# A change to a kernel

A Trainium2 kernel in raw Bass. Each change is traced through the code before it is run; then its result is given, and at the end why.

## The inputs

From the reference program:

~~~python
kernel_name = 'mk_seq_preln_d2_jaxref_r8_4f5690'
~~~

The reference program's inputs, by name, type and shape:

~~~text
L0_attn_x: float32 [4, 512, 256]
L0_attn_Wq: float32 [256, 256]
L0_attn_bq: float32 [256]
L0_attn_Wk: float32 [256, 256]
L0_attn_bk: float32 [256]
L0_attn_Wv: float32 [256, 256]
L0_attn_bv: float32 [256]
L0_attn_Wo: float32 [256, 256]
L0_attn_bo: float32 [256]
L0_ffn_router_w: float32 [256, 64]
L0_ffn_router_bias: float32 [64]
L0_ffn_wg: float32 [64, 256, 64]
L0_ffn_wu: float32 [64, 256, 64]
L0_ffn_wd: float32 [64, 64, 256]
L0_ffn_swg: float32 [2, 256, 256]
L0_ffn_swu: float32 [2, 256, 256]
L0_ffn_swd: float32 [2, 256, 256]
L1_attn_gamma: float32 [256]
L1_attn_beta: float32 [256]
L1_attn_W1: float32 [128, 256]
L1_attn_b1: float32 [128]
L1_attn_W2: float32 [64, 128]
L1_attn_b2: float32 [64]
L1_attn_W3: float32 [1, 64]
L1_attn_b3: float32 [1]
L1_attn_Wqkv: float32 [192, 256]
L1_attn_bqkv: float32 [192]
L1_attn_Wout: float32 [256, 64]
L1_attn_bout: float32 [256]
L1_ffn_weight: float32 [256, 256]
L1_ffn_scale_weight: float32 [256]
L1_ffn_bias: float32 [256]
~~~

## The kernel

This version passes the check below. Parts that the changes do not touch are left out, as marked.

~~~python
from contextlib import ExitStack
import concourse.bass as bass
from concourse import mybir
F32 = mybir.dt.float32
BF16 = mybir.dt.bfloat16
ALU = mybir.AluOpType
ACT = mybir.ActivationFunctionType
AX = mybir.AxisListType
P = 128
B, S, D = 4, 512, 256
N = B * S
TB = S // P
TILES = N // P
C = D // P
# ... lines 15 to 19 left out
HEADS1, HD1, KW = 32, 2, 64
G = HEADS1 // 4
KEEP = int(S * 0.1)
GONE = -3.0e38
OFF = float(2.0 ** 126)
# ... lines 25 to 32 left out
def pause(eng, k):
    eng.sem_inc(k.passed, 1)
# ... lines 35 to 38 left out
def everyone(ap):
    return ap.partition_broadcast(P)
class Kernel:
    def __init__(self, nc, ctx, ins, out):
        self.nc, self.ctx, self.i, self.out = nc, ctx, ins, out
    def sem(self, name):
        return self.ctx.enter_context(self.nc.semaphore(name))
# ... lines 46 to 50 left out
        def _(sp):
            for t in range(4):
                sp.dma_start(k.x[:, 4 * t:4 * t + 4, :],
                             k.i["L0_attn_x"].rearrange("b (t p) d -> b p t d", p=P)[t]).then_inc(x_in, 16)
            sp.wait_ge(x_in, 64)
        @block.gpsimd
        def _(pool):
            pool.memset(k.ident[:, :], 0.0).then_inc(ident_step, 1)
            pool.memset(k.identb[:, :], 0.0).then_inc(ident_step, 1)
            pool.wait_ge(ident_step, 2)
            for m in (k.ident, k.identb):
                pool.affine_select(out=m[:, :], in_=m[:, :], compare_op=ALU.not_equal, fill=1.0, base=0,
                                   pattern=[[-1, P]], channel_multiplier=1).then_inc(ident_step, 1)
            pool.wait_ge(ident_step, 4)
def row_statistics(k, tag, src):
    nc = k.nc
    tile_done, step, root = k.sem(tag + "_tile_done"), k.sem(tag + "_step"), k.sem(tag + "_root")
    with ExitStack() as local:
        def sb(name, shape, dt=F32):
            return local.enter_context(nc.sbuf_tensor(tag + name, shape, dt))
        stats = sb("stats", [P, TILES, 6])
        half, spread, var, std, r0, r1 = (sb(n, [P, TILES]) for n in ("half", "spread", "var", "std", "r0", "r1"))
        block = local.enter_context(nc.Block())
# ... lines 74 to 103 left out
        def _(act):
            act.wait_ge(step, 7)
            act.activation(std[:, :], var[:, :], ACT.Sqrt).then_inc(root, 1)
# ... lines 107 to 114 left out
def first_attention(k):
    nc = k.nc
    i = k.i
    UNITS = HEADS0 * TB
    loaded = k.sem("a0_loaded")
    normed, turned, xt_ready = k.sem("a0_normed"), k.sem("a0_turned"), k.sem("a0_xt_ready")
    qk_done, qk_ready, v_done, v_ready = (k.sem("a0_" + n) for n in ("qk_done", "qk_ready", "v_done", "v_ready"))
    scored, peak, exped, inverse, weighted, wt_done, wt_ready = (
        k.sem("a0_" + n) for n in ("scored", "peak", "exped", "inverse", "weighted", "wt_done", "wt_ready"))
    mixed, mixed_ready, out_done, out_step = (k.sem("a0_" + n) for n in ("mixed", "mixed_ready", "out_done", "out_step"))
    with ExitStack() as local:
        def sb(name, shape, dt=F32):
            return local.enter_context(nc.sbuf_tensor("a0" + name, shape, dt))
# ... lines 128 to 134 left out
        negpeak, total, inv = (sb(n, [P, UNITS]) for n in ("negpeak", "total", "inv"))
# ... lines 136 to 138 left out
        tmp = sb("tmp", [P, 2, S])
        bank = local.enter_context(nc.psum_tensor("a0bank", [P, 8, 512], F32))
        xflat = k.x[:, :, :].rearrange("p t d -> p (t d)")
        block = local.enter_context(nc.Block())
        @block.sync
        def _(sp):
            sp.dma_start(wq[:, :, :], chunked(i["L0_attn_Wq"])).then_inc(loaded, 16)
            sp.dma_start(wk[:, :, :], chunked(i["L0_attn_Wk"])).then_inc(loaded, 16)
            sp.dma_start(wv[:, :, :], chunked(i["L0_attn_Wv"])).then_inc(loaded, 16)
            sp.dma_start(wo[:, :, :], i["L0_attn_Wo"].rearrange("(c p) n -> p c n", p=P)).then_inc(loaded, 16)
            for m in range(2):
                sp.dma_start(bq[:, m:m + 1], column(i["L0_attn_bq"][m * P:(m + 1) * P])).then_inc(loaded, 16)
                sp.dma_start(bk[:, m:m + 1], column(i["L0_attn_bk"][m * P:(m + 1) * P])).then_inc(loaded, 16)
            sp.dma_start(bv[:, :], everyone(i["L0_attn_bv"])).then_inc(loaded, 16)
            sp.dma_start(bo[:, :], everyone(i["L0_attn_bo"])).then_inc(loaded, 16)
# ... lines 154 to 160 left out
        def _(ve):
            ve.wait_ge(loaded, LOADED)
            with ve.Fori(0, B) as b:
# ... lines 164 to 185 left out
                for h in range(2):
                    at = b * (TB * D) + h * S
# ... lines 188 to 203 left out
        def _(act):
            act.wait_ge(loaded, LOADED)
            with act.Fori(0, B) as b:
# ... lines 207 to 214 left out
                for u in range(UNITS):
# ... lines 216 to 218 left out
                    act.activation(w[:, u % 2, :], bank[:, 2 + u % 2, :], ACT.Exp, bias=negpeak[:, u:u + 1],
                                   scale=0.5, accum_out=total[:, u:u + 1]).then_inc(exped, 1)
# ... lines 221 to 284 left out
def router(k):
    nc, i = k.nc, k.i
    loaded, set_up = k.sem("r_loaded"), k.sem("r_set_up")
    normed, turned, xt_ready = k.sem("r_normed"), k.sem("r_turned"), k.sem("r_xt_ready")
    logit_done, logit_ready, logit_turned = k.sem("r_logit_done"), k.sem("r_logit_ready"), k.sem("r_logit_turned")
    step, exped, comb_turned, comb_ready, stored = (k.sem("r_" + n) for n in (
        "step", "exped", "comb_turned", "comb_ready", "stored"))
    PAD = EXPERTS + 8
    with ExitStack() as local:
        def sb(name, shape, dt=F32):
            return local.enter_context(nc.sbuf_tensor("r" + name, shape, dt))
# ... lines 296 to 301 left out
        negpeak, total, inv = sb("negpeak", [P, TB]), sb("total", [P, TB]), sb("inv", [P, TB])
# ... lines 303 to 306 left out
        bank = local.enter_context(nc.psum_tensor("rbank", [P, 8, 512], F32))
        block = local.enter_context(nc.Block())
# ... lines 309 to 322 left out
        def _(pool):
            pool.memset(cap[:, 0:TOPK], -GONE).then_inc(set_up, 1)
            pool.memset(cap[:, TOPK:8], GONE).then_inc(set_up, 1)
            pool.memset(ones[:, :], 1.0).then_inc(set_up, 1)
# ... lines 327 to 412 left out
def experts(k):
    nc, i = k.nc, k.i
    H = N // 2
    R = 4
# ... lines 417 to 421 left out
    with ExitStack() as local:
        def sb(name, shape, dt=F32):
            return local.enter_context(nc.sbuf_tensor("e" + name, shape, dt))
# ... lines 425 to 434 left out
        block = local.enter_context(nc.Block())
# ... lines 436 to 442 left out
        def fetch(sp, tile, r, use, half, shared=None):
# ... lines 444 to 463 left out
        def _(sp):
            with sp.Fori(0, 2) as half:
                with sp.Fori(0, EXPERTS // 2 // R) as m:
                    for r in range(R):
                        fetch(sp, m * R + r, r, half * (2 * HT) + m * (2 * R) + 2 * r + 2, half)
                for r in range(R):
                    t = EXPERTS // 2 + r
                    fetch(sp, t, r, half * (2 * HT) + 2 * t + 2, half, shared=r)
# ... lines 472 to 507 left out
        def _(act):
            with act.Fori(0, 2 * HT) as t:
                for q in range(2):
                    act.wait_ge(hidden_done, t * 4 + 2 * q + 1)
                    act.wait_ge(scaled, t * 2 + q + 1)
                    act.activation(sg[:, q, :], gu[:, 2 * q, :], ACT.Silu).then_inc(gated, 1)
        @block.vector
        def _(ve):
            ve.sem_inc(scaled, 2)
            with ve.Fori(0, 2) as half:
# ... lines 518 to 533 left out
                for z in range(4):
                    at = half * (N // 2 // P * D) + z * 512
# ... lines 536 to 541 left out
def turn_weights_once(k):
    nc, i = k.nc, k.i
    loaded, scaled, turned, ready = (k.sem("w_" + n) for n in ("loaded", "scaled", "turned", "ready"))
    with ExitStack() as local:
        def sb(name, shape, dt=F32):
            return local.enter_context(nc.sbuf_tensor("w" + name, shape, dt))
# ... lines 548 to 550 left out
        wfs, scale = sb("wfs", [P, C, D]), sb("scale", [P, C])
        bank = local.enter_context(nc.psum_tensor("wbank", [P, 8, 512], F32))
        block = local.enter_context(nc.Block())
        wqkv = i["L1_attn_Wqkv"]
        @block.sync
        def _(sp):
            sp.dma_start(w1[:, :], i["L1_attn_W1"]).then_inc(loaded, 16)
            sp.dma_start(w2[:, :], i["L1_attn_W2"]).then_inc(loaded, 16)
            sp.dma_start(wqk[:, :], wqkv[0:P, :]).then_inc(loaded, 16)
            sp.dma_start(wv[:, :], wqkv[P:P + KW, :]).then_inc(loaded, 16)
            sp.dma_start(wout[:, :, :], i["L1_attn_Wout"].rearrange("(o p) n -> p o n", p=P)).then_inc(loaded, 16)
            sp.dma_start(wf[:, :, :], i["L1_ffn_weight"].rearrange("(o p) n -> p o n", p=P)).then_inc(loaded, 16)
            for o in range(2):
                sp.dma_start(scale[:, o:o + 1],
                             column(i["L1_ffn_scale_weight"][o * P:(o + 1) * P])).then_inc(loaded, 16)
        @block.vector
        def _(ve):
            ve.wait_ge(loaded, 128)
            for o in range(2):
                ve.tensor_scalar(wfs[:, o, :], wf[:, o, :], scale[:, o:o + 1], None, ALU.mult).then_inc(scaled, 1)
# ... lines 571 to 582 left out
        def _(pe):
            pe.wait_ge(loaded, 128)
            pe.wait_ge(scaled, 2)
            for dst, src, rows in turns():
                mm = pe.transpose(dst, src, k.ident[0:rows, 0:rows])
            mm.then_inc(turned, 1)
        @block.scalar
        def _(act):
# ... lines 591 to 593 left out
            for z in range(2):
                for c in range(C):
                    for d in range(HD1):
                        at = z * KW
# ... lines 598 to 606 left out
def keep_normalised(k):
    nc = k.nc
    normed, added = k.sem("y_normed"), k.sem("y_added")
    with nc.Block() as block:
        @block.vector
        def _(ve):
            xf, yf = (a[:, :, :].rearrange("p t d -> p (t d)") for a in (k.x, k.y))
            with ve.Fori(0, TILES) as t:
                at = bass.ds(t * D, D)
                ve.tensor_scalar(yf[:, at], xf[:, at], k.mean[:, bass.ds(t, 1)], k.rstd[:, bass.ds(t, 1)],
                                 ALU.subtract, ALU.mult).then_inc(normed, 1)
            with ve.Fori(0, TILES // 2) as t:
                at = bass.ds(t * 2 * D, 2 * D)
# ... lines 620 to 622 left out
def second_projections(k):
    nc, i = k.nc, k.i
    loaded, filled, wiped = k.sem("p_loaded"), k.sem("p_filled"), k.sem("p_wiped")
    normed, turned, xt_ready = k.sem("p_normed"), k.sem("p_turned"), k.sem("p_xt_ready")
# ... lines 627 to 629 left out
    with ExitStack() as local:
        def sb(name, shape, dt=F32):
            return local.enter_context(nc.sbuf_tensor("p" + name, shape, dt))
# ... lines 633 to 639 left out
        bank = local.enter_context(nc.psum_tensor("pbank", [P, 8, 512], F32))
        block = local.enter_context(nc.Block())
        scratch = (k.q_dram, k.k_dram)
        @block.sync
        def _(sp):
# ... lines 645 to 647 left out
            for z in range(2):
                byhead = i["L1_attn_bqkv"][z * KW:(z + 1) * KW].rearrange("(g c d a) -> c d g a", g=G, c=4, a=1)
                for c in range(4):
                    for d in range(HD1):
                        at = (c * HD1 + d) * G
# ... lines 653 to 659 left out
            with sp.Fori(0, B) as b:
                for z in range(2):
                    sp.wait_ge(parted, b * 8 + 4 * z + 4)
                    pause(sp, k)
                    for c in range(4):
                        at = 32 * c + ROW0
# ... lines 666 to 671 left out
        def _(pool):
            pool.memset(fill[:, 0, :], 0.0).then_inc(filled, 1)
            pool.memset(fill[:, 1, :], 1.0).then_inc(filled, 1)
# ... lines 675 to 703 left out
        def _(act):
            act.wait_ge(loaded, 16 * 20)
            with act.Fori(0, B) as b:
                for c in range(C):
                    act.wait_ge(turned, b * C + c + 1)
                    act.activation(xt[:, c, :], bank[:, c, :], ACT.Identity, bias=beta[:, c:c + 1],
                                   scale=gamma[:, c:c + 1]).then_inc(xt_ready, 1)
# ... lines 711 to 715 left out
        def _(pe):
            with pe.Fori(0, B) as b:
                pe.wait_ge(normed, b * TB + TB)
                for c in range(C):
                    for j in range(TB):
                        mm = transpose_features(pe, k, bank[:, c, :], rows, j, c)
                    mm.then_inc(turned, 1)
# ... lines 723 to 726 left out
                for z in range(2):
                    for c in range(C):
                        mm = pe.matmul(bank[0:KW, 4 + z, :], k.wqkvt[:, c, z * KW:(z + 1) * KW], xt[:, c, :],
                                       start=c == 0, stop=c == C - 1)
                    mm.then_inc(qk_done, 1)
                for j in range(TB):
                    for c in range(C):
                        mm = pe.matmul(bank[:, 3, j * KW:(j + 1) * KW], xt[:, c, j * P:(j + 1) * P],
                                       k.wqkvt[:, c, 2 * KW:3 * KW], start=c == 0, stop=c == C - 1)
# ... lines 736 to 739 left out
STEP_I = 8
STEPS = P // STEP_I
def pairwise(k):
    nc, i = k.nc, k.i
    ROUNDS = -(-KEEP // 8)
    assert ROUNDS == STEPS // 2 - 1
    R = 4
    PER = 3 * ROUNDS + 2
    AHEAD1 = 2 * R
    AHEAD2 = 2
    AHEAD3 = R
# ... lines 751 to 756 stand in the diff
        w3, b2, b3 = sb("w3", [P, 1]), sb("b2", [P, 1]), sb("b3", [P, 1])
        bands = sb("bands", [P, STEPS * 34])
        top = sb("top", [P, 2])
        window = sb("window", [P, R, 32])
        shift = sb("shift", [P, R, 4, 2])
        unit1 = sb("unit1", [P, R, STEP_I, S])
        unit2 = sb("unit2", [P, 2, 4, S])
        offdiag = sb("offdiag", [P, TB, S])
# ... lines 765 to 770 stand in the diff
        plus = k.hplus[:, :].rearrange("p (n c x) -> p n c x", c=4, x=32)
        maskf = k.mask[:, :, :].rearrange("p t s -> p (t s)")
        capf = cap[:, :, :].rearrange("p r e -> p (r e)")
        offf = offdiag[:, :, :].rearrange("p t s -> p (t s)")
        @block.sync
        def _(sp):
            for z in range(2):
                sp.dma_start(w3[z * KW:(z + 1) * KW, :], i["L1_attn_W3"].rearrange("o (g a) -> (o g) a", a=1)).then_inc(loaded, 16)
                sp.dma_start(b2[z * KW:(z + 1) * KW, :], column(i["L1_attn_b2"])).then_inc(loaded, 16)
            sp.dma_start(b3[:, :], everyone(i["L1_attn_b3"])).then_inc(loaded, 16)
        @block.gpsimd
        def _(pool):
# ... lines 783 to 785 left out
            pool.memset(cap[:, :, :], -GONE).then_inc(made, 1)
            pool.memset(sim[:, :], 0.0).then_inc(set_up, 1)
            pool.wait_ge(made, 4)
            pool.memset(cap[:, ROUNDS - 1, KEEP - 8 * (ROUNDS - 1):8], GONE).then_inc(made, 1)
            for q, n, base in ((0, 1, (TB - 1) * P), (1, TB - 1, 0)):
                part = offdiag[:, q:q + n, :]
                pool.affine_select(out=part, in_=part, compare_op=ALU.not_equal, fill=0.0,
# ... lines 793 to 799 left out
            pool.tensor_scalar(bands[:, :].rearrange("p (r x) -> p r x", x=34)[:, :, 0:2],
                               top[:, :].unsqueeze(1).broadcast_to([P, STEPS, 2]), w3[:, 0:1], None,
                               ALU.mult).then_inc(set_up, 1)
            pool.wait_ge(set_up, 2)
            with pool.Fori(0, TILES) as n:
                with pool.Fori(0, STEPS // R) as m:
                    for u in range(R):
# ... lines 807 to 809 left out
                        pool.tensor_copy(shift[:, u, :, :].unsqueeze(1),
                                         plus[:, bass.ds(n, 1), :, bass.ds(m * (2 * R) + 2 * u, 2)]).then_inc(shifted, 1)
                        pool.wait_ge(summed, t + 1)
                        pause(pool, k)
                        pool.tensor_copy(window[:, u, :],
                                         bands[:, bass.ds(m * (32 * R) + 32 * u, 32)]).then_inc(windowed, 1)
        def first_layer(ve, b, t, u, extra=None):
# ... lines 817 to 819 left out
            for j in range(STEP_I):
                ve.tensor_scalar(unit1[:, u, j, :], k.hneg[:, bass.ds(b * S, S)],
                                 shift[:, u, j // 2, j % 2:j % 2 + 1], 0.0, ALU.add, ALU.max).then_inc(units, 1)
                if extra and j in extra:
                    extra[j]()
        def search_round(ve, r, done):
            def top8():
                ve.wait_ge(search, done)
                pause(ve, k)
                ve.max(best[:, :], work[:, :]).then_inc(search, 1)
            def capped():
                ve.wait_ge(search, done + 1)
                ve.tensor_tensor(cut[:, :], best[:, :], capf[:, bass.ds(r * 8, 8)], ALU.min).then_inc(search, 1)
            def taken():
                ve.wait_ge(search, done + 2)
                pause(ve, k)
                ve.match_replace(work[:, :], cut[:, :], work[:, :], GONE).then_inc(search, 1)
            return top8, capped, taken
        def begin_search(ve, n, q):
            ve.wait_ge(sim_out, n + 1)
            ve.wait_ge(search, n * PER + 1)
            pause(ve, k)
            ve.tensor_tensor(work[:, :], sim[:, :], offf[:, bass.ds(q * S, S)], ALU.mult).then_inc(search, 1)
        def end_search(ve, n):
            ve.wait_ge(search, n * PER + PER)
# ... lines 845 to 850 stand in the diff
            ve.sem_inc(search, 1)
            ve.wait_ge(set_up, 2)
            with ve.Fori(0, B) as b:
                with ve.Fori(0, TB) as q:
                    n = b * TB + q
                    t0, s0 = n * STEPS, n * PER + 2
# ... lines 857 to 862 left out
                    with ve.Fori(0, STEPS // R - 1) as m:
# ... lines 864 to 868 left out
            begin_search(ve, TILES, 0)
            for r in range(ROUNDS):
                for part in search_round(ve, r, TILES * PER + 2 + 3 * r):
# ... lines 872 to 881 stand in the diff
                    for v in range(2):
                        t = n * STEPS + m * 2 + v
                        for h in range(2):
                            act.wait_ge(products, t * 2 + h + 1 + AHEAD1)
                            act.wait_ge(summed, t + (AHEAD3 - 1))
                            act.activation(unit2[:, v, 2 * h:2 * h + 2, :], pre[:, h, :, :], ACT.Relu,
                                           bias=b2[:, 0:1]).then_inc(hidden, 1)
# ... lines 889 to 894 stand in the diff
                pe.wait_ge(hidden, t * 2 + h + 1)
                for c in range(2 * h, 2 * h + 2):
                    for s in range(2):
                        mm = pe.matmul(pre[s * KW:(s + 1) * KW, h, c % 2, :], k.w2t[:, :], unit1[:, u, 2 * c + s, :],
                                       start=True, stop=True)
                mm.then_inc(products, 1)
        def third_layer(pe, n, t, u, first=False):
            pe.wait_ge(windowed, t + 1)
            pe.wait_ge(hidden, t * 2 + 2 + AHEAD2)
            if first:
                pe.wait_ge(sim_out, n + 1)
            for c in range(4):
# ... lines 907 to 950 stand in the diff
        neg = sb("neg", [P, TB, 4])
# ... lines 952 to 975 stand in the diff
                    sp.wait_ge(masked, b * (8 * G) + 8 * g + 8)
                    pause(sp, k)
                    u = g % R
                    sp.dma_start(qs[:, u, :], qd[:, g * S:(g + 1) * S]).then_inc(q_in[u], 16)
                    sp.dma_start(ks[:, u, :], kd[:, g * S:(g + 1) * S]).then_inc(k_in[u], 16)
        @block.gpsimd
        def _(pool):
            pool.memset(peak_parts[:, :, :, :], 0.0).then_inc(set_up, 1)
            pool.memset(vg[:, :, :, :, :], 0.0).then_inc(set_up, 1)
            pool.wait_ge(set_up, 2)
            pool.memset(vg[:, :, :, :, 2:3], 1.0).then_inc(set_up, 1)
            vt = k.v[:, :, :].rearrange("p t (g c d) -> p t g c d", c=4, d=2)
            with pool.Fori(0, B) as b:
                for g in range(G):
                    pool.wait_ge(mixed, b * G + g + 1)
# ... lines 991 to 1000 stand in the diff
            pe.matmul(s1[:, n % 2, :], qs[32 * c:32 * c + 32, g % R, q * P:(q + 1) * P],
                      ks[32 * c:32 * c + 32, g % R, :], start=True, stop=True).then_inc(scored, 1)
        def turn_peaks(pe, it):
            pe.wait_ge(split, it * SPLIT + SPLIT + 1)
            pause(pe, k)
# ... lines 1006 to 1037 stand in the diff
            pe.sem_inc(mixed, 2)
# ... lines 1039 to 1111 stand in the diff
            ve.wait_ge(peak, it * U + U + 2)
            ve.wait_ge(peaks_turned, it + 1)
            ve.tensor_scalar(neg[:, :, :], peaks[:, :, :], -1.0, None, ALU.mult).then_inc(split, n.up())
            ve.wait_ge(split, n.now())
# ... lines 1116 to 1120 left out
            ve.wait_ge(split, n.now())
            ve.tensor_tensor(part(2), rest[:, :, :], part(1), ALU.subtract).then_inc(split, n.up())
            assert n.n == SPLIT
        def add_peaks(ve, it, g):
# ... lines 1125 to 1171 stand in the diff
        "loaded", "normed", "turned", "xt_ready", "done", "step"))
    stored = [k.sem(f"f_stored{z}") for z in range(2)]
    with ExitStack() as local:
        def sb(name, shape, dt=F32):
            return local.enter_context(nc.sbuf_tensor("f" + name, shape, dt))
        bias = sb("bias", [P, D])
        rows, xt = sb("rows", [P, 2, TB, D]), sb("xt", [P, 2, C, S])
        tmp = sb("tmp", [P, 2, TB, D])
        bank = local.enter_context(nc.psum_tensor("fbank", [P, 2, 4, 512], F32))
        xf = k.x[:, :, :].rearrange("p t d -> p (t d)")
        outs = k.out.rearrange("b (t p) d -> p b t d", p=P)
        block = local.enter_context(nc.Block())
        @block.sync
        def _(sp):
            sp.dma_start(bias[:, :], everyone(i["L1_ffn_bias"])).then_inc(loaded, 16)
            for b in range(B):
                sp.wait_ge(step, 4 * b + 4)
                sp.dma_start(outs[:, b, :, :], tmp[:, b % 2, :, :]).then_inc(stored[b % 2], 16)
            for z in range(2):
                sp.wait_ge(stored[z], 16 * B // 2)
        @block.vector
        def _(ve):
            ve.wait_ge(loaded, 16)
            for b in range(B + 1):
                if b < B:
                    if b >= 2:
                        ve.wait_ge(turned, 2 * b - 2)
                    for j in range(TB):
                        normalise_tile(ve, k, k.x, rows[:, b % 2, :, :], b, j).then_inc(normed, 1)
                if b:
# ... lines 1202 to 1205 left out
                    for h in range(2):
                        part = tmp[:, a % 2, 2 * h:2 * h + 2, :]
                        ve.tensor_tensor(part, bank[:, a % 2, 2 + h, :].rearrange("p (t n) -> p t n", t=2),
                                         bias[:, :].unsqueeze(1).broadcast_to([P, 2, D]), ALU.add).then_inc(step, 1)
                    ve.wait_ge(step, 4 * a + 2)
                    for h in range(2):
                        part = tmp[:, a % 2, 2 * h:2 * h + 2, :]
                        ve.tensor_tensor(part, part, k.x[:, a * TB + 2 * h:a * TB + 2 * h + 2, :],
                                         ALU.add).then_inc(step, 1)
        @block.scalar
        def _(act):
            for b in range(B):
                for c in range(C):
                    act.wait_ge(turned, b * C + c + 1)
                    if b >= 2:
                        act.wait_ge(done, b - 1)
                    act.activation(xt[:, b % 2, c, :], bank[:, b % 2, c, :], ACT.Copy).then_inc(xt_ready, 1)
        @block.tensor
        def _(pe):
            for b in range(B):
# ... lines 1226 to 1229 left out
                for c in range(C):
                    for j in range(TB):
                        mm = transpose_features(pe, k, bank[:, b % 2, c, :], rows[:, b % 2, :, :], j, c)
                    mm.then_inc(turned, 1)
# ... lines 1234 to 1239 left out
def build(nc, ins, out):
    with ExitStack() as ctx:
        k = Kernel(nc, ctx, ins, out)
        def sb(name, shape, dt=F32, of=ctx):
            return of.enter_context(nc.sbuf_tensor(name, shape, dt))
        k.x = sb("x", [P, TILES, D])
        k.ident, k.identb = sb("ident", [P, P]), sb("identb", [P, P], BF16)
        k.mean, k.rstd = sb("mean", [P, TILES]), sb("rstd", [P, TILES])
        k.passed = k.sem("passed")
# ... lines 1249 to 1252 left out
        with ExitStack() as local:
# ... lines 1254 to 1257 left out
        k.w1t, k.wqkvt, k.w2t = sb("w1t", [P, C, P]), sb("wqkvt", [P, C, 3 * KW]), sb("w2t", [P, KW])
        k.woutt, k.wft = sb("woutt", [KW, D]), sb("wft", [P, C, D])
        k.q_dram = nc.dram_tensor("q_parts", (B, P, G, S), BF16, kind="Internal").ap()
# ... lines 1261 to 1266 stand in the diff
            k.hneg, k.hplus = sb("hneg", [P, N], of=local), sb("hplus", [P, N], of=local)
            with ExitStack() as inner:
                k.y = sb("y", [P, TILES, D], of=inner)
                keep_normalised(k)
                row_statistics(k, "ln3", k.y)
# ... lines 1272 to 1277 stand in the diff
          "L0_attn_Wo", "L0_attn_bo", "L0_ffn_router_w", "L0_ffn_router_bias", "L0_ffn_wg", "L0_ffn_wu",
          "L0_ffn_wd", "L0_ffn_swg", "L0_ffn_swu", "L0_ffn_swd", "L1_attn_gamma", "L1_attn_beta", "L1_attn_W1",
          "L1_attn_b1", "L1_attn_W2", "L1_attn_b2", "L1_attn_W3", "L1_attn_b3", "L1_attn_Wqkv", "L1_attn_bqkv",
          "L1_attn_Wout", "L1_attn_bout", "L1_ffn_weight", "L1_ffn_scale_weight", "L1_ffn_bias"]
def kernel(**inputs):
# ... lines 1283 to 1291 left out
    out = nc.dram_tensor("out", (B, S, D), F32, kind="ExternalOutput").ap()
    build(nc, aps, out)
    return run_bass_kernel_spmd(nc, [arrays], core_ids=[0]).results[0]["out"]
~~~

## The check

Each version is built for the chip and then run in the instruction-level simulator with its race detector on. The run must end, and the outputs must be finite and agree with the reference within bounds. A version can fail by a data race, a semaphore race, a deadlock, NaN or inf, wrong values, a read of memory that it has not written, or a refusal by the build. The simulator fills memory that was never written with NaN and refuses most reads of bytes that still belong to an earlier tile.

## Change 1, to the kernel above

~~~diff
--- before.py
+++ after.py
@@ -751,6 +751,7 @@
     loaded, set_up, made = k.sem("s_loaded"), k.sem("s_set_up"), k.sem("s_made")
     shifted, windowed, units, products, hidden, summed, sim_out, search = (k.sem("s_" + n) for n in (
         "shifted", "windowed", "units", "products", "hidden", "summed", "sim_out", "search"))
+    mask_made, mask_turned, mask_kept = k.sem("s_mask_made"), k.sem("s_mask_turned"), k.sem("s_mask_kept")
     with ExitStack() as local:
         def sb(name, shape, dt=F32):
             return local.enter_context(nc.sbuf_tensor("s" + name, shape, dt))
@@ -765,6 +766,8 @@
         sim, work = sb("sim", [P, S]), sb("work", [P, S])
         best, cut = sb("best", [P, 8]), sb("cut", [P, 8])
         cap = sb("cap", [P, ROUNDS, 8])
+        mask_now = sb("mask_now", [P, S], BF16)
+        turned = local.enter_context(nc.psum_tensor("sturned", [P, 1024], BF16))
         pre = local.enter_context(nc.psum_tensor("spre", [P, 2, 2, 512], F32))
         simp = local.enter_context(nc.psum_tensor("ssims", [P, 512], F32))
         block = local.enter_context(nc.Block())
@@ -845,6 +848,8 @@
             pause(ve, k)
             ve.tensor_scalar(maskf[:, bass.ds(n * S, S)], work[:, :], GONE, -OFF, ALU.not_equal,
                              ALU.mult).then_inc(search, 1)
+            ve.wait_ge(mask_turned, n + 1)
+            ve.tensor_scalar(mask_now[:, :], work[:, :], GONE, -OFF, ALU.not_equal, ALU.mult).then_inc(mask_made, 1)
         @block.vector
         def _(ve):
             ve.sem_inc(units, R * STEP_I)
@@ -872,10 +877,16 @@
                     part()
             end_search(ve, TILES)
             ve.wait_ge(search, (TILES + 1) * PER + 1)
+            ve.wait_ge(mask_made, TILES + 1)
+        mask_tf = k.mask_t[:, :, :, :].rearrange("p t j s -> p (t j s)")
+        def keep_mask(act, n):
+            act.wait_ge(mask_turned, n + 2)
+            act.activation(mask_tf[:, bass.ds(n * S, S)], turned[:, 0:S], ACT.Copy).then_inc(mask_kept, 1)
         @block.scalar
         def _(act):
             act.sem_inc(hidden, AHEAD2)
             act.sem_inc(sim_out, 1)
+            act.sem_inc(mask_kept, 1)
             act.wait_ge(loaded, 80)
             with act.Fori(0, TILES) as n:
                 with act.Fori(0, STEPS // 2) as m:
@@ -889,6 +900,8 @@
                 act.wait_ge(summed, n * STEPS + STEPS + AHEAD3)
                 act.wait_ge(search, n * PER + 2)
                 act.activation(sim[:, :], simp[:, :], ACT.Identity, bias=b3[:, 0:1]).then_inc(sim_out, 1)
+                keep_mask(act, n)
+            keep_mask(act, TILES)
         def second_layer(pe, t, u):
             for h in range(2):
                 pe.wait_ge(units, t * STEP_I + (R * STEP_I + 4 * h + 4))
@@ -907,44 +920,59 @@
                 mm = pe.matmul(simp[32 * c:32 * c + 32, :], window[:, u, :], unit2[:, u % 2, c, :], start=first,
                                stop=False, skip_group_check=True)
             mm.then_inc(summed, 1)
+        def turn_mask(pe, n):
+            pe.wait_ge(mask_made, n + 1)
+            pe.wait_ge(mask_kept, n + 1)
+            for j in range(TB):
+                mm = pe.transpose(turned[:, j * P:(j + 1) * P], mask_now[:, j * P:(j + 1) * P], k.identb[:, :])
+            mm.then_inc(mask_turned, 1)
+        def tile(pe, n, more):
+            t0 = n * STEPS
+            for u in range(1, R):
+                second_layer(pe, t0 + u, u)
+                third_layer(pe, n, t0 + u - 1, u - 1, first=u == 1)
+            with pe.Fori(0, STEPS // R - 1) as m:
+                for u in range(R):
+                    t = t0 + m * R + (R + u)
+                    second_layer(pe, t, u)
+                    third_layer(pe, n, t - 1, (u - 1) % R)
+            if more:
+                second_layer(pe, t0 + STEPS, 0)
+            turn_mask(pe, n)
+            third_layer(pe, n, t0 + STEPS - 1, R - 1)
         @block.tensor
         def _(pe):
             pe.sem_inc(products, AHEAD1)
             pe.sem_inc(summed, AHEAD3)
+            pe.sem_inc(mask_turned, 1)
             pe.wait_ge(set_up, 2)
-            with pe.Fori(0, TILES) as n:
-                t0 = n * STEPS
-                for u in range(R):
-                    second_layer(pe, t0 + u, u)
-                    if u:
-                        third_layer(pe, n, t0 + u - 1, u - 1, first=u == 1)
-                with pe.Fori(0, STEPS // R - 1) as m:
-                    for u in range(R):
-                        t = t0 + m * R + (R + u)
-                        second_layer(pe, t, u)
-                        third_layer(pe, n, t - 1, (u - 1) % R)
-                third_layer(pe, n, t0 + STEPS - 1, R - 1)
+            second_layer(pe, 0, 0)
+            with pe.Fori(0, TILES - 1) as n:
+                tile(pe, n, True)
+            tile(pe, TILES - 1, False)
+            turn_mask(pe, TILES)
 def second_attention(k):
-    nc, i = k.nc, k.i
+    nc = k.nc
     U = 4 * TB
-    loaded, set_up = k.sem("a1_loaded"), k.sem("a1_set_up")
-    q_in, k_in = ([k.sem(f"a1_{n}{r}") for r in range(4)] for n in ("q_in", "k_in"))
+    R = 4
+    set_up = k.sem("a1_set_up")
+    q_in, k_in = ([k.sem(f"a1_{n}{r}") for r in range(R)] for n in ("q_in", "k_in"))
     v_in = k.sem("a1_v_in")
-    mask_in, mask_turned, mask_ready = (k.sem("a1_" + n) for n in ("mask_in", "mask_turned", "mask_ready"))
     scored, peak, split, peaks_turned, q_ready = (k.sem("a1_" + n) for n in (
         "scored", "peak", "split", "peaks_turned", "q_ready"))
     masked, exped, mixed, mixed_ready, mixed_turned, normal = (k.sem("a1_" + n) for n in (
         "masked", "exped", "mixed", "mixed_ready", "mixed_turned", "normal"))
-    ao_turned, ao_ready, out_done, out_step = (k.sem("a1_" + n) for n in ("ao_turned", "ao_ready", "out_done", "out_step"))
     SPLIT = 5
+    LASTG = B * G - 1
+    UNITS_AT = (3, 3, 3, 3, 2, 2, 0, 0)
+    assert sum(UNITS_AT) == U
+    NORMAL_AT = sum(UNITS_AT[:5])
     with ExitStack() as local:
         def sb(name, shape, dt=F32):
             return local.enter_context(nc.sbuf_tensor("b" + name, shape, dt))
-        R = 4
         qs, ks = sb("qs", [P, R, S], BF16), sb("ks", [P, R, S], BF16)
         qm = sb("qm", [P, 2, S], BF16)
         vg = sb("vg", [P, 2, TB, 4, 32])
-        mask_t = sb("mask_t", [P, TB, S], BF16)
         junk = sb("junk", [P, 2, S], BF16)
         peaks = sb("peaks", [P, TB, 4])
         rest = sb("rest", [P, TB, 4])
@@ -952,24 +980,19 @@
         peak_parts = sb("peak_parts", [P, TB, 4, 32], BF16)
         pt = sb("pt", [P, 2, 4, TB, S])
         mixed_s = sb("mixed_s", [P, S])
-        mask_s = sb("mask_s", [P, TB, S], BF16)
         inv = sb("inv", [P, TB, 4])
-        ao = sb("ao", [P, TB, KW])
-        ao_t = sb("ao_t", [KW, S])
-        bout = sb("bout", [P, D])
-        tmp = sb("tmp", [P, 2, S])
         s1 = local.enter_context(nc.psum_tensor("bs1", [P, 2, 512], F32))
         s2 = local.enter_context(nc.psum_tensor("bs2", [P, 2, 2, 512], F32))
         om = local.enter_context(nc.psum_tensor("bom", [P, 512], F32))
         misc = local.enter_context(nc.psum_tensor("bmisc", [P, 512], F32))
         miscb = misc[:, :].bitcast(BF16)
         block = local.enter_context(nc.Block())
-        xf = k.x[:, :, :].rearrange("p t d -> p (t d)")
         maskf = k.mask[:, :, :].rearrange("p t s -> p (t s)")
+        mask_t = k.mask_t[:, :, :, :].rearrange("p t j s -> p j t s")
         parts_flat = peak_parts[:, :, :, :].rearrange("p q c r -> p q (c r)")
+        ao_groups = k.ao[:, :, :].rearrange("p t (g c d) -> p t g c d", c=4, d=HD1)
         @block.sync
         def _(sp):
-            sp.dma_start(bout[:, :], everyone(i["L1_attn_bout"])).then_inc(loaded, 16)
             with sp.Fori(0, B) as b:
                 qd, kd = (a.rearrange("b p g s -> (b p) (g s)")[bass.ds(b * P, P), :] for a in (k.q_dram, k.k_dram))
                 for g in range(G):
@@ -991,10 +1014,10 @@
                     pause(pool, k)
                     pool.tensor_copy(vg[:, g % 2, :, :, 0:2],
                                      vt[:, bass.ds(b * TB, TB), g, :, :]).then_inc(v_in, 1)
-        def scores1(pe, b, it, g, n):
+        def scores1(pe, it, g, n):
             c, q = divmod(n, TB)
             if n == 0:
-                uses = b * (16 * G // R) + (g // R * 16 + 16)
+                uses = (it - g % R) * (16 // R) + 16
                 pe.wait_ge(q_in[g % R], uses)
                 pe.wait_ge(k_in[g % R], uses)
             pe.wait_ge(peak, it * U + n + 1)
@@ -1006,32 +1029,50 @@
             for q in range(TB):
                 mm = pe.transpose(miscb[:, q * P:(q + 1) * P], parts_flat[:, q, :], k.identb[:, :])
             mm.then_inc(peaks_turned, 1)
-        def scores2(pe, it, g, n):
+        def scores2(pe, b, it, g, n):
             c, h = divmod(n, 2)
             if n == 0:
                 pe.wait_ge(q_ready, it + 1)
             pe.wait_ge(exped, it * 8 + n + 1)
             for z in range(2):
                 j = 2 * h + z
-                pe.matmul(s2[:, n % 2, z, :], k.identb[:, :], mask_t[:, j, :], start=True, stop=False)
-                mm = pe.matmul(s2[:, n % 2, z, :], ks[32 * c:32 * c + 32, g % R, j * P:(j + 1) * P],
-                               qm[32 * c:32 * c + 32, g % 2, :], start=False, stop=True)
+                pe.matmul(s2[:, n % 2, z, :], ks[32 * c:32 * c + 32, g % R, j * P:(j + 1) * P],
+                          qm[32 * c:32 * c + 32, g % 2, :], start=True, stop=False)
+                mm = pe.matmul(s2[:, n % 2, z, :].rearrange("p (t s) -> p t s", t=TB), k.identb[:, :],
+                               mask_t[:, j, bass.ds(b * TB + 1, TB), :], start=False, stop=True)
             mm.then_inc(masked, 1)
-        def mix(pe, it, g):
-            pe.wait_ge(exped, it * 8 + 8 + 2)
-            pe.wait_ge(v_in, it + 1)
-            pe.wait_ge(mixed_ready, it + 1)
-            for j in range(TB):
-                for c in range(4):
-                    mm = pe.matmul(om[32 * c:32 * c + 32, :], vg[:, g % 2, j, c, :], pt[:, g % 2, c, j, :],
-                                   start=j == 0, stop=j == TB - 1, skip_group_check=True)
-            mm.then_inc(mixed, 1)
-        def turn_mixed(pe, it):
+        def mix(pe, it, g, j):
+            if j == 0:
+                pe.wait_ge(v_in, it + 1)
+                pe.wait_ge(mixed_ready, it + 1)
+            pe.wait_ge(exped, it * 8 + (7 if j < 2 else 8) + 2)
+            for c in range(4):
+                mm = pe.matmul(om[32 * c:32 * c + 32, :], vg[:, g % 2, j, c, :], pt[:, g % 2, c, j, :],
+                               start=j == 0, stop=j == TB - 1, skip_group_check=True)
+            if j == TB - 1:
+                mm.then_inc(mixed, 1)
+        def turn_mixed(pe, it, peaks_added):
             pe.wait_ge(mixed_ready, it + 2)
-            pe.wait_ge(q_ready, it + 1)
+            pe.wait_ge(q_ready, peaks_added)
             for q in range(TB):
                 mm = pe.transpose(misc[:, q * P:(q + 1) * P], mixed_s[:, q * P:(q + 1) * P], k.ident[:, :])
             mm.then_inc(mixed_turned, 1)
+        def group_on_tensor(pe, b, g, first, last):
+            it = b * G + g
+            n1 = 0
+            for n in range(8):
+                if n == 7 and not last:
+                    pe.wait_ge(normal, it * 2 + 1)
+                    turn_peaks(pe, it + 1)
+                scores2(pe, b, it, g, n)
+                if n < TB and not first:
+                    mix(pe, it - 1, (g - 1) % G, n)
+                if not last:
+                    for _ in range(UNITS_AT[n]):
+                        scores1(pe, it + 1, (g + 1) % G, n1)
+                        n1 += 1
+                if n == 5 and not first:
+                    turn_mixed(pe, it - 1, it + 1)
         @block.tensor
         def _(pe):
             pe.sem_inc(masked, 8 * R)
@@ -1039,73 +1080,53 @@
             pe.sem_inc(mixed_turned, 1)
             pe.sem_inc(peaks_turned, 1)
             pe.wait_ge(set_up, 3)
-            with pe.Fori(0, B) as b:
-                t0 = b * G
-                pe.wait_ge(mask_in, b + 1)
-                for j in range(TB):
-                    pe.wait_ge(mask_ready, b * TB + j + 1)
-                    pe.wait_ge(normal, b * (2 * G) + 1)
-                    pause(pe, k)
-                    for q in range(TB):
-                        mm = pe.transpose(miscb[:, q * P:(q + 1) * P], mask_s[:, q, j * P:(j + 1) * P], k.identb[:, :])
-                    mm.then_inc(mask_turned, 1)
-                for n in range(U):
-                    scores1(pe, b, t0, 0, n)
-                pe.wait_ge(mask_ready, b * TB + TB + 1)
-                turn_peaks(pe, t0)
+            for n in range(U):
+                scores1(pe, 0, 0, n)
+            turn_peaks(pe, 0)
+            for g in range(G):
+                group_on_tensor(pe, 0, g, g == 0, False)
+            with pe.Fori(1, B - 1) as b:
                 for g in range(G):
-                    for n in range(8):
-                        scores2(pe, t0 + g, g, n)
-                        if g < G - 1:
-                            scores1(pe, b, t0 + g + 1, g + 1, 2 * n)
-                            scores1(pe, b, t0 + g + 1, g + 1, 2 * n + 1)
-                    mix(pe, t0 + g, g)
-                    turn_mixed(pe, t0 + g)
-                    if g < G - 1:
-                        pe.wait_ge(normal, (t0 + g) * 2 + 3)
-                        turn_peaks(pe, t0 + g + 1)
-                pe.wait_ge(normal, (t0 + G) * 2 + 1)
-                pause(pe, k)
-                for q in range(TB):
-                    mm = pe.transpose(misc[0:KW, q * P:(q + 1) * P], ao[:, q, :], k.ident[:, :])
-                mm.then_inc(ao_turned, 1)
-                pe.wait_ge(ao_ready, b + 1)
-                for q in range(TB):
-                    mm = pe.matmul(s1[:, q // 2, (q % 2) * D:(q % 2) * D + D], ao_t[:, q * P:(q + 1) * P],
-                                   k.woutt[:, :], start=True, stop=True)
-                mm.then_inc(out_done, 1)
-                pe.wait_ge(out_step, b * 4 + 2)
+                    group_on_tensor(pe, b, g, False, False)
+            for g in range(G):
+                group_on_tensor(pe, B - 1, g, False, g == G - 1)
+            for j in range(TB):
+                mix(pe, LASTG, G - 1, j)
+            turn_mixed(pe, LASTG, B * G)
+        def group_on_scalar(act, b, g, first):
+            it = b * G + g
+            for n in range(8):
+                c, h = divmod(n, 2)
+                act.wait_ge(masked, it * 8 + n + 1 + 8 * R)
+                if n == 0:
+                    act.wait_ge(mixed, it + 1)
+                act.activation(pt[:, g % 2, c, 2 * h:2 * h + 2, :], s2[:, n % 2, :, :], ACT.Exp,
+                               scale=HD1 ** -0.5).then_inc(exped, 1)
+                if n == 4 and not first:
+                    take_mixed(act, it - 1)
+        def take_mixed(act, it):
+            act.wait_ge(mixed, it + 3)
+            act.wait_ge(mixed_turned, it + 1)
+            act.activation(mixed_s[:, :], om[:, :], ACT.Copy).then_inc(mixed_ready, 1)
         @block.scalar
         def _(act):
             act.sem_inc(exped, 2)
             act.sem_inc(mixed_ready, 1)
-            act.sem_inc(mask_ready, 1)
-            with act.Fori(0, B) as b:
-                t0 = b * G
-                for j in range(TB):
-                    act.wait_ge(mask_turned, b * TB + j + 1)
-                    act.activation(mask_t[:, j, :], miscb[:, 0:S], ACT.Copy).then_inc(mask_ready, 1)
+            for g in range(G):
+                group_on_scalar(act, 0, g, g == 0)
+            with act.Fori(1, B) as b:
                 for g in range(G):
-                    for n in range(8):
-                        c, h = divmod(n, 2)
-                        act.wait_ge(masked, (t0 + g) * 8 + n + 1 + 8 * R)
-                        if n == 0:
-                            act.wait_ge(mixed, t0 + g + 1)
-                        act.activation(pt[:, g % 2, c, 2 * h:2 * h + 2, :], s2[:, n % 2, :, :], ACT.Exp,
-                                       scale=HD1 ** -0.5).then_inc(exped, 1)
-                    act.wait_ge(mixed, t0 + g + 3)
-                    act.wait_ge(mixed_turned, t0 + g + 1)
-                    act.activation(mixed_s[:, :], om[:, :], ACT.Copy).then_inc(mixed_ready, 1)
-                act.wait_ge(ao_turned, b + 1)
-                act.activation(ao_t[:, :], misc[0:KW, :], ACT.Copy).then_inc(ao_ready, 1)
-        def find_peaks(ve, b, it, g, n):
+                    group_on_scalar(act, b, g, False)
+            take_mixed(act, LASTG)
+        def find_peak(ve, b, it, n):
             c, q = divmod(n, TB)
             if n == 0:
                 ve.wait_ge(split, it * SPLIT + 1)
             ve.wait_ge(scored, it * U + n + 1)
+            ve.wait_ge(peak, it * U + n + 1)
             pause(ve, k)
-            ve.tensor_tensor_reduce(junk[:, n % 2, :], s1[:, n % 2, :], mask_s[:, q, :], 1.0, GONE, ALU.add, ALU.max,
-                                    peaks[:, q, c:c + 1]).then_inc(peak, 1)
+            ve.tensor_tensor_reduce(junk[:, n % 2, :], s1[:, n % 2, :], maskf[:, bass.ds(b * (TB * S) + (q + 1) * S, S)],
+                                    1.0, GONE, ALU.add, ALU.max, peaks[:, q, c:c + 1]).then_inc(peak, 1)
         def split_peaks(ve, it):
             n = Tally(it, SPLIT, 1)
             part = lambda z: peak_parts[:, :, :, z]
@@ -1125,47 +1146,98 @@
             ve.wait_ge(peaks_turned, it + 2)
             ve.wait_ge(masked, it * 8 + 8 * R - 8)
             ve.tensor_tensor(qm[:, g % 2, :], miscb[:, 0:S], qs[:, g % R, :], ALU.add).then_inc(q_ready, 1)
-        def normalise(ve, it, g):
+        def normalise(ve, b, it, g):
             ve.wait_ge(mixed_turned, it + 2)
             o = misc[:, :].rearrange("p (q c r) -> p q c r", q=TB, c=4)
+            ve.wait_ge(normal, it * 2 + 1)
             ve.reciprocal(inv[:, :, :], o[:, :, :, 2]).then_inc(normal, 1)
             ve.wait_ge(normal, it * 2 + 2)
-            ve.tensor_tensor(ao[:, :, 8 * g:8 * g + 8].rearrange("p q (c d) -> p q c d", c=4), o[:, :, :, 0:2],
-                             inv[:, :, :].unsqueeze(3).broadcast_to([P, TB, 4, 2]), ALU.mult).then_inc(normal, 1)
+            ve.tensor_tensor(ao_groups[:, bass.ds(b * TB, TB), g, :, :], o[:, :, :, 0:2],
+                             inv[:, :, :].unsqueeze(3).broadcast_to([P, TB, 4, HD1]), ALU.mult).then_inc(normal, 1)
+        def group_on_vector(ve, b, g, first, last):
+            it = b * G + g
+            last_b, last_g = (b, g - 1) if g else (b - 1, G - 1)
+            next_b, next_g = (b, g + 1) if g < G - 1 else (b + 1, 0)
+            for n in range(U + 1):
+                if n == NORMAL_AT and not first:
+                    normalise(ve, last_b, it - 1, last_g)
+                if n < U and not last:
+                    find_peak(ve, next_b, it + 1, n)
+            if not last:
+                split_peaks(ve, it + 1)
+                add_peaks(ve, it + 1, next_g)
         @block.vector
         def _(ve):
             ve.sem_inc(peak, 2)
             ve.sem_inc(split, 1)
             ve.sem_inc(normal, 1)
             ve.wait_ge(set_up, 3)
+            for n in range(U):
+                find_peak(ve, 0, 0, n)
+            split_peaks(ve, 0)
+            add_peaks(ve, 0, 0)
+            for g in range(G):
+                group_on_vector(ve, 0, g, g == 0, False)
+            with ve.Fori(1, B - 1) as b:
+                for g in range(G):
+                    group_on_vector(ve, b, g, False, False)
+            for g in range(G):
+                group_on_vector(ve, B - 1, g, False, g == G - 1)
+            normalise(ve, B - 1, LASTG, G - 1)
+            ve.wait_ge(normal, B * G * 2 + 1)
+def second_output(k):
+    nc = k.nc
+    loaded, ao_turned, ao_ready, out_done, step = (k.sem("o_" + n) for n in (
+        "loaded", "ao_turned", "ao_ready", "out_done", "step"))
+    with ExitStack() as local:
+        ao_t = local.enter_context(nc.sbuf_tensor("oao_t", [KW, 2, S], F32))
+        bout = local.enter_context(nc.sbuf_tensor("obout", [P, D], F32))
+        tmp = local.enter_context(nc.sbuf_tensor("otmp", [P, 2, 2, S], F32))
+        turned = local.enter_context(nc.psum_tensor("oturned", [P, 2, 512], F32))
+        out = local.enter_context(nc.psum_tensor("oout", [P, 2, 2, 512], F32))
+        block = local.enter_context(nc.Block())
+        @block.sync
+        def _(sp):
+            sp.dma_start(bout[:, :], everyone(k.i["L1_attn_bout"])).then_inc(loaded, 16)
+        @block.tensor
+        def _(pe):
+            for b in range(B + 1):
+                if b < B:
+                    if b >= 2:
+                        pe.wait_ge(ao_ready, b - 1)
+                    for q in range(TB):
+                        mm = pe.transpose(turned[0:KW, b % 2, q * P:(q + 1) * P], k.ao[:, b * TB + q, :], k.ident[:, :])
+                    mm.then_inc(ao_turned, 1)
+                if b:
+                    pe.wait_ge(ao_ready, b)
+                    if b >= 3:
+                        pe.wait_ge(step, 4 * (b - 3) + 2)
+                    for q in range(TB):
+                        mm = pe.matmul(out[:, (b - 1) % 2, q // 2, (q % 2) * D:(q % 2) * D + D],
+                                       ao_t[:, (b - 1) % 2, q * P:(q + 1) * P], k.woutt[:, :], start=True, stop=True)
+                    mm.then_inc(out_done, 1)
+        @block.scalar
+        def _(act):
+            for b in range(B):
+                act.wait_ge(ao_turned, b + 1)
+                if b >= 2:
+                    act.wait_ge(out_done, b - 1)
+                act.activation(ao_t[:, b % 2, :], turned[0:KW, b % 2, :], ACT.Copy).then_inc(ao_ready, 1)
+        @block.vector
+        def _(ve):
             ve.wait_ge(loaded, 16)
-            with ve.Fori(0, B) as b:
-                t0 = b * G
-                ve.tensor_copy(mask_s[:, :, :].rearrange("p t s -> p (t s)"),
-                               maskf[:, bass.ds(b * (TB * S) + S, TB * S)]).then_inc(mask_in, 1)
-                ve.wait_ge(mask_in, b + 1)
-                for n in range(U):
-                    find_peaks(ve, b, t0, 0, n)
-                split_peaks(ve, t0)
-                add_peaks(ve, t0, 0)
-                for g in range(G):
-                    if g < G - 1:
-                        for n in range(U):
-                            find_peaks(ve, b, t0 + g + 1, g + 1, n)
-                        split_peaks(ve, t0 + g + 1)
-                    normalise(ve, t0 + g, g)
-                    if g < G - 1:
-                        add_peaks(ve, t0 + g + 1, g + 1)
+            for b in range(B):
                 ve.wait_ge(out_done, b + 1)
+                ve.wait_ge(step, 4 * b)
                 for h in range(2):
-                    ve.tensor_tensor(tmp[:, h, :].rearrange("p (t n) -> p t n", t=2),
-                                     s1[:, h, :].rearrange("p (t n) -> p t n", t=2),
-                                     bout[:, :].unsqueeze(1).broadcast_to([P, 2, D]), ALU.add).then_inc(out_step, 1)
-                ve.wait_ge(out_step, b * 4 + 2)
+                    ve.tensor_tensor(tmp[:, b % 2, h, :].rearrange("p (t n) -> p t n", t=2),
+                                     out[:, b % 2, h, :].rearrange("p (t n) -> p t n", t=2),
+                                     bout[:, :].unsqueeze(1).broadcast_to([P, 2, D]), ALU.add).then_inc(step, 1)
+                ve.wait_ge(step, 4 * b + 2)
                 for h in range(2):
-                    at = bass.ds(b * (TB * D) + h * S, S)
-                    ve.tensor_tensor(xf[:, at], xf[:, at], tmp[:, h, :], ALU.add).then_inc(out_step, 1)
-                ve.wait_ge(out_step, b * 4 + 4)
+                    x = k.x[:, b * TB + 2 * h:b * TB + 2 * h + 2, :].rearrange("p t d -> p (t d)")
+                    ve.tensor_tensor(x, x, tmp[:, b % 2, h, :], ALU.add).then_inc(step, 1)
+            ve.wait_ge(step, 4 * B)
 def last_layer(k):
     nc, i = k.nc, k.i
     loaded, normed, turned, xt_ready, done, step = (k.sem("f_" + n) for n in (
@@ -1261,6 +1333,8 @@
         k.k_dram = nc.dram_tensor("k_parts", (B, P, G, S), BF16, kind="Internal").ap()
         k.v = sb("v", [P, TILES, KW])
         k.mask = sb("mask", [P, TILES + 1, S], BF16)
+        k.mask_t = sb("mask_t", [P, TILES + 1, TB, P], BF16)
+        k.ao = sb("ao", [P, TILES, KW])
         turn_weights_once(k)
         row_statistics(k, "ln2", k.x)
         with ExitStack() as local:
@@ -1272,6 +1346,7 @@
                 second_projections(k)
             pairwise(k)
         second_attention(k)
+        second_output(k)
         row_statistics(k, "ln4", k.x)
         last_layer(k)
 INPUTS = ["L0_attn_x", "L0_attn_Wq", "L0_attn_bq", "L0_attn_Wk", "L0_attn_bk", "L0_attn_Wv", "L0_attn_bv",
~~~

### Trace

1. Inventory in diff order.
 - `pairwise`: semaphores `mask_made`, `mask_turned`, `mask_kept`; SBUF `mask_now` [P,512] BF16; PSUM `turned`, one bank.
 - `end_search`: a second mask write, into `mask_now`.
 - Scalar: `keep_mask` copies `turned` into slot n of `k.mask_t`.
 - Tensor: `turn_mask`; the loop becomes `tile`, with `second_layer(t0+STEPS, 0)` pulled ahead of the last third layer.
 - `second_attention`: mask copy, mask transposes and output projection removed. Score/mask matmul order swapped. `mix` split by j. `turn_mixed` takes `peaks_added`. Groups are pipelined across b. `ao` moves to `k.ao`.
 - `second_output`: new block, with PSUM `turned` (2 banks) and `out` (4 banks).
 - `build`: `k.mask_t` and `k.ao` allocated, new call added.

2. Space. `pairwise` PSUM is `turned` 1 + `pre` 4 + `simp` 1 = 6 banks. Attention PSUM is 2+4+1+1 = 8. The new persistent SBUF is 17*4*128*2 = 17408 B for `mask_t` plus 4096 B for `ao`. In `pairwise` the large tiles are `unit1` 65536, `unit2` 16384, `offdiag` 8192, `hneg`/`hplus` 16384, `x` 16384, two masks 34816, and small ones near 20 KB. That is about 180 KB, below the roughly 208 KiB usable on trn2.

3. Can `end_search` and `turn_mask` lock each other? `end_search(n)` waits `mask_turned >= n+1`. The initial 1 plus `turn_mask(0..n-1)` gives n+1. `turn_mask(n)` waits `mask_made >= n+1`, given by `end_search(n)`, and `mask_kept >= n+1`, given by 1 plus n copies. At n=0 both start values serve; at n=16 the counts wanted are 17 and 17, with `keep_mask(15)` issued before `keep_mask(TILES)`. No cycle.

4. Does `second_layer(t0+16, 0)` before `turn_mask(n)` hang? It needs units of step t0+16. Those must not sit behind `begin_search(n+1)`, which needs `sim_out >= n+2` and hence `third_layer(t0+15)`. The vector prologue, lines 857 to 862, is left out. The assertion `ROUNDS == STEPS // 2 - 1` (7 rounds, 6 of them fitting the 12 looped steps) suits one round in the prologue, with early steps ahead of the search, but the printed lines do not prove it. For `hidden`, the scalar engine at step t0+15 needs `summed >= t+3`, meaning third layers through t0+13; these are issued. No hang is visible.

5. Is `work` overwritten while the `mask_now` instruction reads it? `begin_search(n+1)` waits `sim_out >= n+2`. The sim copy waits `summed` for the last `third_layer`, which PE issues after `turn_mask` waited `mask_made >= n+1`. The read is ordered before the overwrite.

6. Layout of `mask_t`. Block j of `mask_now`, transposed, puts key on the partition and query on the free axis, stored at [p, n, j, s]. The view `p t j s -> p j t s` indexed `[:, j, ds(b*4+1, 4), :]` is [128,4,128] against the output [128,4,128]. Slots b*4+1 to b*4+4 match the `(q + 1) * S` offset used in `find_peak`. The bf16 transpose writes 128 contiguous elements, an even run on an aligned start, which the Trainium skill's PSUM page accepts. `start=True` now sits on the score matmul, and the mask accumulates over the same columns.

7. Exp and mix counts. `exped` starts at 2. Keys j<2 need n=6, value it*8+9, and the code asks for it*8+7+2. Later j asks for it*8+10, which is n=7. Scalar n=0 asks `mixed >= it+1`, so mix it-2 has finished with this `pt` slot. `om` reuse: mix waits `mixed_ready >= it+1`, after the copy of it-1.

8. Deadlock in the pipelined groups. `scores1` totals after n=0..5 are 3, 6, 9, 12, 14, 16. `NORMAL_AT` is 14. `scores1` unit 15 needs peaks 0..13, which vector finishes before `normalise`. Then PE reaches `turn_mixed(it-1)` at n=5, vector continues with 14 and 15, and `turn_peaks(it+1)` follows at n=7. `take_mixed(it-1)` needs mix j=3, issued after scores2 n=3. No cycle.

9. DMA counts: `(it - g % R)*4+16` at it=13, g=5 is 12*4+16 = 64. The old form gives 32+16+16 = 64. They agree.

10. `misc` is shared by peaks and mixed outputs. Who orders each overwrite? In a middle trip, it=10: `turn_mixed(9)` waits `q_ready >= 11`, so `add_peaks(10)` has read the peaks. `normalise(9)` reads `misc`. `turn_peaks(11)` comes after `pe.wait_ge(normal, it * 2 + 1)` = 21, which is 1 plus two for each of normalise 0..9. Closed there.

11. Now the last trip, it=31, `last=True`. At n=5 PE issues `turn_mixed(30, 32)`. The vector engine's `normalise(30)` reads all of `misc` twice: `reciprocal` and the `tensor_tensor`. At n=7 the guard `if n == 7 and not last` skips both the `normal` wait and `turn_peaks`. PE then runs the mixes of 31 and `turn_mixed(pe, LASTG, B * G)`, which overwrites `misc`.

12. Does anything else order `normalise(30)` before that write? `mixed_ready >= 33` comes from `take_mixed(31)` on scalar, which waits `mixed >= 34` and `mixed_turned >= 32`, both raised by PE. `q_ready >= 32` comes from `add_peaks(31)`, issued in vector group 30, whereas `normalise(30)` is issued in vector group 31, later. `scores2` 6 and 7 wait `exped`, from scalar. Mix waits `v_in`, from pool, which waits `mixed`. Scalar's exps wait `masked` and `mixed`. No PE wait after `turn_mixed(30)` receives any later vector increment. The only `normal` wait left is vector's own. So the PE write and the vector reads of one PSUM bank are unordered.

13. The likely timing puts `normalise(30)` well before `turn_mixed(31)`, so values would probably come out right. A detector that follows semaphore order still sees the pair. The PSUM page also demands a semaphore guard per bank and quadrant between TensorE writes and VectorE reads.

14. `second_output`: `turned` slot reuse waits `ao_ready >= b-1`; `ao_t` reuse waits `out_done >= b-1`; `out` reuse at b=3 waits `step >= 2`; `tmp` waits `step >= 4b`. `k.ao` is fully written over t and g before its reads, closed by `ve.wait_ge(normal, B * G * 2 + 1)`. These hold.

15. Weighing: counts, layout and space close, apart from the unseen vector prologue. The one fault found is at the drained end of attention, where dropping `turn_peaks` also drops the `normal` wait protecting `misc`. It is missing on every schedule. The forecast is a data race between `turn_mixed(31)` and `normalise(30)`; the remaining chance is that the detector sees only accesses overlapping in time.

Verdict before the run: it fails with a data race (chance of passing: 17 in 100).

### Result

The version failed with a data race.

~~~text
PsumBankConflict: PSUM bank conflict (core 0): PE WRITE(bmisc) and the earlier DVE READ(bmisc) both use PSUM bank 7, partitions 0-31, and nothing orders them: the earlier instruction is DVE instruction #4648 and engine PE is only synchronized with DVE instructions through #4646.
Prior Instruction I-10204 : DVE TensorTensor wait:S[a1_normal]>=62 out=[dt.float32@ao_set+816:[[1024, 128], [64, 4], [1, 8]]] in=[dt.float32@bmisc_set:[[512, 128], [32, 16], [1, 2]], dt.float32@binv_set:[[16, 128], [1, 16], [0, 2]]] op=AluOpType.mult  update:S[a1_normal]++1
Current Instruction I-7084 :  PE Matmult wait:S[a1_q_ready]>=32 out=[dt.float32@bmisc_set:[[512, 128], [1, 128]]] in=[dt.float32@ident_set:[[128, 128], [1, 128]], dt.float32@bmixed_s_set:[[512, 128], [1, 128]]] start_tensor_calc=True stop_tensor_calc=True is_transpose=True tile_size=(128, 128) tile_position=(0, 0) 
~~~

## Trying a fix

Steps 11 and 12 found it: the PE write to `bmisc`, waiting only `a1_q_ready>=32`, is `turn_mixed(pe, LASTG, B * G)`; DVE #4648 is the `tensor_tensor` of `normalise(30)`, which raises `normal` from 62 to 63. Only this drained call lacks the wait; supply `normal >= 63` there.

~~~diff
--- before.py
+++ after.py
@@ -1093,4 +1093,5 @@
             for j in range(TB):
                 mix(pe, LASTG, G - 1, j)
+            pe.wait_ge(normal, LASTG * 2 + 1)
             turn_mixed(pe, LASTG, B * G)
         def group_on_scalar(act, b, g, first):
~~~

`LASTG * 2 + 1` is 63, the start value plus two for each of `normalise` 0 to 30, so both reads end first. No cycle arises: `normalise(30)` needs `mixed_turned >= 32`, raised by the earlier `turn_mixed(30, 32)`. The next `normal` increment, in `normalise(31)`, waits for the patched transposes, so the count cannot race. The remaining risk is a hidden fault in `second_output` or wrong values at the end; passing is likely. Chance of passing: 86 in 100.

The patched version passed the check.

The run confirms that `normal >= 63` clears the report and that the rest of the check passes, in the simulator only, since the patched version was not run on a chip. The patch cures the fault. It takes back no part of the change. Another place is `if n == 7 and not last`: keeping the `normal` wait when `last` is true also gives 63, but earlier.

## Why change 1 failed

The Trainium skill's PSUM page gives the deciding rule: accesses of two engines to one bank and quadrant need a semaphore order. The first kernel had it: PE passed `pe.wait_ge(normal, (t0 + g) * 2 + 3)` before turning the last group's peaks, and its last `turn_mixed` came later.

On a chip an overlap would raise `PSUM_COLLISION`, with mostly wrong values read; the mixes and scalar copy between make it unlikely.

The trace in hindsight. The forecast was right, by the real cause. Steps 11 and 12 decided it. One detail of step 11 is false: `normalise(30)` does not read all of `misc`. The reciprocal reads column 2 of each group of 32 and the multiply reads columns 0 and 1, as the `[32, 16], [1, 2]` pattern in the message shows; the bank is the same, so the forecast does not change.

Step 4 rested on the left-out vector prologue. The failing run itself got past `pairwise` to the last group of `second_attention`, and the patched version ran to its end, which settles the hang question for the simulator only. Step 15's doubt, that the detector might see only accesses overlapping in time, is settled: the message objects that "nothing orders them".

To carry over. When a software-pipelined loop gets a peeled last trip under a `not last` guard, list each wait the guard skips and check that every later access which that wait kept apart from another engine's accesses is still ordered by some path. In PSUM this covers any two engines' accesses to one bank and quadrant, whatever columns they touch.
